# A change to a kernel

A Trainium2 kernel in raw Bass. Each change is traced through the code before it is run; then its result is given, and at the end why.

## The inputs

The reference program's inputs, by name, type and shape:

~~~text
x: float32 [16, 128, 128]
ctx_1024: float32 [16, 128, 128]
L0_xattn_Wq: float32 [128, 128]
L0_xattn_bq: float32 [128]
L0_xattn_Wk: float32 [128, 128]
L0_xattn_bk: float32 [128]
L0_xattn_Wv: float32 [128, 128]
L0_xattn_bv: float32 [128]
L0_xattn_Wo: float32 [128, 128]
L0_xattn_bo: float32 [128]
L0_ffn_Wr: float32 [128, 16]
L0_ffn_Wg: float32 [16, 128, 64]
L0_ffn_Wu: float32 [16, 128, 64]
L0_ffn_Wd: float32 [16, 64, 128]
L0_ffn_Sg: float32 [128, 128]
L0_ffn_Su: float32 [128, 128]
L0_ffn_Sd: float32 [128, 128]
~~~

## The kernel

This version passes the check below. Parts that the changes do not touch are left out, as marked.

~~~python
from contextlib import ExitStack
import numpy as np
import concourse.bass as bass
from concourse import mybir
F32 = mybir.dt.float32
F32R = mybir.dt.float32r
F16 = mybir.dt.float16
BF16 = mybir.dt.bfloat16
ALU = mybir.AluOpType
ACT = mybir.ActivationFunctionType
AX_X = mybir.AxisListType.X
P = 128
H, DH = 16, 8
HG = 4
NHG = H // HG
NB = 2
T = NB * P
E, FE = 16, 64
NCH = E * FE // P + 1
SHARED = NCH - 1
PAIRS = SHARED // 2
EPS = 1e-5
BIAS_A = 1000.0
BIAS_SCALE = 16384.0
SPLIT_SLOPES = 7
SMALL_SLOPES = 4
SROWS = 4 * DH
ZROWS = 96
AROWS = ZROWS + 2
def at_start(i):
    return isinstance(i, int) and i == 0
def slopes():
    hh = np.arange(1, H + 1, dtype=np.float32)
    return np.exp(-np.power(np.float32(5000.0), (hh - 1) / (H - 1) * np.float32(0.8))).astype(np.float32)
def constants():
    i = np.arange(P)
    dist = ((BIAS_A + np.abs(i[:, None] - i[None, :])) / BIAS_SCALE).astype(np.float16)
    feature = np.arange(E * FE).reshape(SHARED, P)
    select = (np.arange(E)[:, None, None] == feature[None] // FE).astype(np.float32)
    return {"c_ident": np.eye(P, dtype=np.float32), "c_dist": dist, "c_select": select}
def xattn_moe_kernel(nc, x, ctxT, wqkvoT, bqk, bv, bo, wgT, wuT, wd, wr, c_ident, c_dist, c_select, out):
    NG = x.shape[1] // NB
# ... lines 43 to 48 left out
    with stack:
        def sb(name, shape, dt=F32):
            return stack.enter_context(nc.sbuf_tensor(name, shape, dt))
        def psum(name, shape):
            return stack.enter_context(nc.psum_tensor(name, shape, F32))
        def sem(name):
            return stack.enter_context(nc.semaphore(name))
        x_all = sb("x_all", [P, NG * NB, P])
        x1_all = sb("x1_all", [P, NG * NB, P])
        wT = sb("wT", [P, 4, P])
# ... lines 59 to 71 left out
        neg_half, eps_sb = sb("neg_half", [P, NB]), sb("eps_sb", [P, NB])
        ctx_all = sb("ctx_all", [P, NG * T])
        ctx_g = sb("ctx_g", [P, T])
        stats1, mv1 = sb("stats1", [P, NB, 6]), sb("mv1", [P, NB, 2])
        ve1, rstd1 = sb("ve1", [P, NB]), sb("rstd1", [P, NB])
        xn, xnT = sb("xn", [P, NB, P]), sb("xnT", [P, T])
        qk_parts = sb("qk_parts", [P, 4, 2, T], F16)
        stacks_sb = sb("stacks_sb", [AROWS, H, 2, T], F16)
        qs, ks = stacks_sb[:, :, 0], stacks_sb[:, :, 1]
        v_aug = sb("v_aug", [P, NB, 2, 4, 32])
        nmax = sb("nmax", [P, NB, H])
        nsplit = sb("nsplit", [P, NB, 2, H], F16)
        nmT = sb("nmT", [2 * H, NB, P], F16)
        probs = sb("probs", [P, NB, H * P])
        pv_sb = sb("pv_sb", [P, 4 * P])
        rden = sb("rden", [P, 4, 4])
        attn, attnT = sb("attn", [P, P]), sb("attnT", [P, P])
        xb = sb("xb", [P, NB, P])
        stats2, mv2 = sb("stats2", [P, NB, 6]), sb("mv2", [P, NB, 2])
        ve2, rstd2 = sb("ve2", [P, NB]), sb("rstd2", [P, NB])
        x2n = sb("x2n", [P, NB, P])
        x2_hi, x2_lo = sb("x2_hi", [P, T], F32R), sb("x2_lo", [P, T], F32R)
        lmax, lsh, le = sb("lmax", [P, NB]), sb("lsh", [P, NB, E]), sb("le", [P, NB, E])
        lsum, lrec = sb("lsum", [P, NB]), sb("lrec", [P, NB])
        pr = sb("pr", [P, NB, E + 8])
        top8, drop8 = sb("top8", [P, NB, 8]), sb("drop8", [P, NB, 8])
        rest = sb("rest", [P, NB, E + 8])
        cw = sb("cw", [P, NB, E])
        cwT = sb("cwT", [E, T])
        select_r = sb("select_r", [E, SHARED, P], F32R)
        cwT_hi, cwT_lo = sb("cwT_hi", [E, T], F32R), sb("cwT_lo", [E, T], F32R)
        crep = sb("crep", [P, NCH - 1, T])
        th, tg = sb("th", [P, 2, T]), sb("tg", [P, 2, T])
        hid = sb("hid", [P, NCH, T])
        carrier, pool_carrier = sb("carrier", [P, 1]), sb("pool_carrier", [P, 2])
        cw_dram = nc.dram_tensor("cw_dram", [NG, E, T], F32, kind="Internal").ap()
        ps_s = [psum("ps_s0", [P, 512]), psum("ps_s1", [P, 512])]
        ps_st = [psum("ps_st0", [P, 512]), psum("ps_st1", [P, 512])]
        ps_pv = psum("ps_pv", [P, 512])
        ps_up = [psum("ps_up0", [P, 2, T]), psum("ps_up1", [P, 2, T])]
        ps_m = psum("ps_m", [P, 512])
        ps_nm = ps_pv[0:2 * H, T:T + P // 2].bitcast(F16)
        ps_qk, ps_v = ps_st[1], ps_s[1][:, 0:T]
        ps_x2T, ps_lg, ps_cwT = ps_st[0][:, 0:T], ps_st[0][:, T:T + NB * E], ps_pv[0:E, 0:T]
        ps_xT = ps_st[0][:, T:2 * T]
        ps_dn, ps_aT, ps_o = ps_m[:, 0:T], ps_m[:, T:T + P], ps_m[:, T + P:2 * T]
        ps_spread = [bank[:, i * T:(i + 1) * T] for bank in (ps_s[0], ps_s[1], ps_st[1], ps_st[0]) for i in range(2)]
        s_x, s_wqkvo, s_small, s_const, s_wg, s_wu, s_wd = (
            sem(n) for n in ("s_x", "s_wqkvo", "s_small", "s_const", "s_wg", "s_wu", "s_wd"))
        s_ctx, s_stack, s_cwd, s_crep, s_out = (sem(n) for n in ("s_ctx", "s_stack", "s_cwd", "s_crep", "s_out"))
        s_nm = [sem("s_nm0"), sem("s_nm1")]
        pool_setup, dve_setup, act_setup = sem("pool_setup"), sem("dve_setup"), sem("act_setup")
        xT_mm, qk_mm, v_mm, s_mm, nm_mm, st_mm, pv_mm, pvT_mm, aT_mm, o_mm, x2T_mm, lg_mm, cwT_mm, up_mm, dn_mm = (
            sem(n) for n in ("xT_mm", "qk_mm", "v_mm", "s_mm", "nm_mm", "st_mm", "pv_mm", "pvT_mm", "aT_mm", "o_mm",
                             "x2T_mm", "lg_mm", "cwT_mm", "up_mm", "dn_mm"))
        xT_sb, qkhi_sb, nm_sb, exp_sb, pvev_sb, aT_sb, x2hi_sb, lexp_sb, cwT_sb, tanh_sb = (
            sem(n) for n in ("xT_sb", "qkhi_sb", "nm_sb", "exp_sb", "pvev_sb", "aT_sb", "x2hi_sb", "lexp_sb", "cwT_sb",
                             "tanh_sb"))
        st1_sb, mv1_sb, xn_sb, qklo_sb, v_sb, max_sb, nh_sb, ns_sb, rden_sb, attn_sb, x1_sb, st2_sb, mv2_sb, x2n_sb = (
            sem(n) for n in ("st1_sb", "mv1_sb", "xn_sb", "qklo_sb", "v_sb", "max_sb", "nh_sb", "ns_sb", "rden_sb",
                             "attn_sb", "x1_sb", "st2_sb", "mv2_sb", "x2n_sb"))
        x2lo_sb, lmax_sb, lsh_sb, route_sb, cw_sb, tg_sb, hid_sb, y_sb = (
            sem(n) for n in ("x2lo_sb", "lmax_sb", "lsh_sb", "route_sb", "cw_sb", "tg_sb", "hid_sb", "y_sb"))
        ve1_sb, rstd1_sb, xb_sb, ve2_sb, rstd2_sb, hc_sb, pairs_sb, ctx_sb = (
            sem(n) for n in ("ve1_sb", "rstd1_sb", "xb_sb", "ve2_sb", "rstd2_sb", "hc_sb", "pairs_sb", "ctx_sb"))
        own = sem("pool_own")
        s_select, select_sb, cwTlo_sb, spread_mm, hw_sb = (
            sem(n) for n in ("s_select", "select_sb", "cwTlo_sb", "spread_mm", "hw_sb"))
        first_pairs = sem("first_pairs")
        stack_pads = sem("stack_pads")
        ROUTE = 6
        def run_steps(eng, step):
            step(0, 1, 2, 3)
            with eng.Fori(0, (NG - 4) // 2) as turn:
                for k in range(1, 3):
                    step(*(turn * 2 + (k + i) for i in range(4)))
            step(NG - 3, NG - 2, NG - 1, None)
            step(NG - 2, NG - 1, None, None)
        block = stack.enter_context(nc.Block())
        @block.sync
        def _(sp):
            def stacks(p):
                if not at_start(p):
                    sp.wait_ge(st_mm, 2 * NHG * p)
                for t in range(4):
                    if at_start(p):
                        sp.wait_ge((qkhi_sb, qklo_sb, first_pairs, first_pairs)[t], (2, 2, 2, 3)[t])
                    sp.dma_start(stacks_sb[DH * t:DH * (t + 1)].rearrange("d h k t -> d h (k t)"),
                                 qk_parts[:, t].rearrange("p k t -> p (k t)")).then_inc(s_stack, 16)
            def shift_rows(a, b):
                sp.wait_ge(nm_sb, 2 * a + b + 1)
                sp.dma_start(qs[ZROWS:AROWS, :, b * P:(b + 1) * P], nmT[:, b, :]).then_inc(s_nm[b], 16)
            def spread_weights(f):
                if not at_start(f):
                    sp.wait_ge(hc_sb, PAIRS * f)
                sp.wait_ge(cwT_sb, f + 1)
                sp.dma_start(cw_dram[f], cwT[:]).then_inc(s_cwd, 16)
                sp.wait_ge(s_cwd, 16 * f + 16)
                for odd in range(2):
                    src = bass.AP(cw_dram.tensor, f * (E * T) + odd * T, [[0, FE], [2 * T, E // 2], [1, T]])
                    sp.dma_start(crep[FE * odd:FE * (odd + 1), :, :], src).then_inc(s_crep, 16)
            def store(f):
                sp.wait_ge(y_sb, f + 1)
                sp.dma_start(out[:, bass.ds(f * NB, NB), :], x1_all[:, bass.ds(f * NB, NB), :]).then_inc(s_out, 16)
            def load_rest():
                sp.wait_ge(s_nm[0], 16)
                sp.wait_ge(s_nm[1], 16)
                sp.dma_start(x_all[:, 2 * NB:, :], x[:, 2 * NB:, :]).then_inc(s_x, 16)
                sp.dma_start(wd_sb[:], wd).then_inc(s_wd, 16)
                sp.dma_start(ctx_all[:, 2 * T:], ctxT[:, 2 * T:]).then_inc(s_ctx, 16)
                sp.dma_start(select[:], c_select).then_inc(s_select, 16)
            def step(f, a, p, q):
                if a is not None:
                    shift_rows(a, 0)
                    shift_rows(a, 1)
                    if at_start(a): load_rest()
                if f is not None:
                    spread_weights(f)
                if f is not None and not at_start(f):
                    store(f - 1)
                if p is not None:
                    stacks(p)
            sp.dma_start(x_all[:, 0:2 * NB, :], x[:, 0:2 * NB, :]).then_inc(s_x, 16)
            sp.dma_start(ident[:], c_ident).then_inc(s_const, 16)
            sp.dma_start(wT[:], wqkvoT).then_inc(s_wqkvo, 16)
            sp.dma_start(bqk_sb[:], bqk).then_inc(s_wqkvo, 16)
            sp.dma_start(ctx_all[:, 0:2 * T], ctxT[:, 0:2 * T]).then_inc(s_ctx, 16)
            sp.dma_start(dist16[:], c_dist).then_inc(s_const, 16)
            sp.dma_start(bv_rep[:], bass.AP(bv.tensor, 0, [[0, P], [1, P]])).then_inc(s_small, 16)
            sp.dma_start(bo_rep[:], bass.AP(bo.tensor, 0, [[0, P], [1, P]])).then_inc(s_small, 16)
            step(None, None, None, 0)
            step(None, None, 0, 1)
            step(None, 0, 1, 2)
            run_steps(sp, step)
            store(NG - 2)
            store(NG - 1)
            sp.wait_ge(s_out, 16 * NG)
        @block.tensor
        def _(pe):
            mm = nc.tensor.matmul
            def keep_clock(n):
                for _ in range(n):
                    nc.tensor.transpose(ps_up[1][:, 0, 0:P], ident[:], ident[:])
            def project_x(p):
                pe.wait_ge(xn_sb, p + 1)
                if at_start(p):
                    pe.wait_ge(s_const, 32)
                for b in range(NB):
                    last = nc.tensor.transpose(ps_xT[:, b * P:(b + 1) * P], xn[:, b, :], ident[:])
                last.then_inc(xT_mm, 1)
            def project_q(p):
                pe.wait_ge(xT_sb, p + 1)
                if at_start(p):
                    pe.wait_ge(dve_setup, 2)
                    pe.wait_ge(s_wqkvo, 32)
                mm(ps_qk[:, 0:T], wT[:, 0, :], xnT[:], start=True, stop=True)
            def project_k(p):
                if at_start(p):
                    pe.wait_ge(s_ctx, 16)
                elif isinstance(p, int) and p == 2:
                    pe.wait_ge(s_ctx, 32)
                mm(ps_qk[:, T:2 * T], wT[:, 1, :], ctx_all[:, bass.ds(p * T, T)], start=True, stop=True).then_inc(qk_mm, 1)
            def project_v(p):
                pe.wait_ge(ctx_sb, p + 1)
                if not at_start(p):
                    pe.wait_ge(max_sb, 2 * NHG * p)
                for b in range(NB):
                    last = mm(ps_v[:, b * P:(b + 1) * P], ctx_g[:, b * P:(b + 1) * P], wT[:, 2, :], start=True, stop=True)
                last.then_inc(v_mm, 1)
            def scores(a, b, g):
                bank, n = ps_s[g % 2], 2 * NHG * a + NHG * b + g
                if b == 0 and g == 0:
                    pe.wait_ge(s_stack, 64 * a + 64)
                    if at_start(a):
                        pe.wait_ge(act_setup, 1)
                        pe.wait_ge(own, 8)
                        pe.wait_ge(stack_pads, 2)
                elif b == 0 and g == 1:
                    pe.wait_ge(v_sb, a + 1)
                else:
                    pe.wait_ge(max_sb, n - 1)
                if g == 0:
                    mm(bank[:], dist16[:], slope_hi[:, 0:HG, :], start=True, stop=False, skip_group_check=True)
                for h in range(HG * g, HG * g + HG):
                    o = (h - HG * g) * P
                    last = mm(bank[:, o:o + P], qs[0:ZROWS, h, b * P:(b + 1) * P], ks[0:ZROWS, h, b * P:(b + 1) * P],
                              start=(g > 0), stop=True, skip_group_check=True)
                last.then_inc(s_mm, 1)
            def shift_T(a, b):
                pe.wait_ge(ns_sb, 2 * a + b + 1)
                if b == 1:
                    pe.wait_ge(nm_sb, 2 * a + 1)
                nc.tensor.transpose(ps_nm, nsplit[:, b, :, :].rearrange("p s h -> p (s h)"), ident16[:]).then_inc(nm_mm, 1)
            def scores_T(a, b, g, f=None, p=None):
                bank = ps_st[g % 2]
                if f is not None:
                    pe.wait_ge(lsh_sb, f + 1)
                if p is not None:
                    pe.wait_ge(qklo_sb, 2 * p + 2)
                if at_start(a) and b == 0:
                    if g >= 2:
                        pe.wait_ge(exp_sb, g - 1)
                else:
                    pe.wait_ge(exp_sb, 2 * NHG * a + NHG * b + g - 1)
                if g == 0:
                    pe.wait_ge(s_nm[b], 16 * a + 16)
                    if at_start(a):
                        pe.wait_ge(act_setup, 2)
                        pe.wait_ge(stack_pads, 3)
                h0, first = HG * g, True
                n_split = min(max(SPLIT_SLOPES - h0, 0), HG)
                n_small = min(max(SPLIT_SLOPES + SMALL_SLOPES - h0, 0), HG) - n_split
                if n_split:
                    for part in (slope_hi, slope_lo):
# ... lines 286 to 299 left out
            def weigh_values(a, b, f=None):
# ... lines 301 to 304 left out
                if f is not None:
                    pe.wait_ge(cwT_sb, f + 1)
                if not (at_start(a) and b == 0):
                    pe.wait_ge(attn_sb, 2 * a + b)
                for r in range(2):
# ... lines 310 to 315 left out
            def values_T(a, b):
                pe.wait_ge(pvev_sb, 2 * a + b + 1)
                for l in range(4):
                    last = nc.tensor.transpose(ps_pv[:, l * P:(l + 1) * P], pv_sb[:, l * P:(l + 1) * P], ident[:])
                last.then_inc(pvT_mm, 1)
            def attention_T(a, b, f):
                pe.wait_ge(attn_sb, 2 * a + b + 1)
                if not (at_start(a) and b == 0):
                    pe.wait_ge(x1_sb, 2 * a + b)
                if f is not None and not at_start(f):
                    pe.wait_ge(y_sb, f)
                nc.tensor.transpose(ps_aT, attn[:], ident[:]).then_inc(aT_mm, 1)
            def project_out(a, b):
                pe.wait_ge(aT_sb, 2 * a + b + 1)
                mm(ps_o, attnT[:], wT[:, 3, :], start=True, stop=True).then_inc(o_mm, 1)
            def expert_in_T(f):
                pe.wait_ge(x2n_sb, NB * f + NB)
                for b in range(NB):
                    last = nc.tensor.transpose(ps_x2T[:, b * P:(b + 1) * P], x2n[:, b, :], ident[:])
                last.then_inc(x2T_mm, 1)
            def router(f):
                for b in range(NB):
                    for n, (u, w) in enumerate(((x2_lo, wr_hi), (x2_hi, wr_lo), (x2_hi, wr_hi))):
                        last = mm(ps_lg[:, b * E:(b + 1) * E], u[:, b * P:(b + 1) * P], w[:], start=(n == 0), stop=(n == 2))
                last.then_inc(lg_mm, 1)
            def weights_T(f, a):
                pe.wait_ge(cw_sb, f + 1)
                if a is not None:
                    pe.wait_ge(nm_sb, 2 * a + 2)
                for b in range(NB):
                    last = nc.tensor.transpose(ps_cwT[:, b * P:(b + 1) * P], cw[:, b, :], ident[:])
                last.then_inc(cwT_mm, 1)
            def up(f, c):
                if c == 0:
                    pe.wait_ge(x2hi_sb, f + 1)
                    if at_start(f):
                        pe.wait_ge(act_setup, 5)
                        pe.wait_ge(dve_setup, 5)
                if not (at_start(f) and c < 2):
                    pe.wait_ge(hid_sb, NCH * f + max(c - 1, 0))
                gate_up = ((wg_hi, wg_lo), (wu_hi, wu_lo))
                for k, weights in enumerate(gate_up):
                    for n, w in enumerate(weights):
                        mm(ps_up[c % 2][:, k, :], w[:, c, :], x2_hi[:], start=(k == 0 and n == 0), stop=False,
                           skip_group_check=True)
                if c == 0:
# ... lines 362 to 365 left out
            def down(f, chunks, out_product=None, weighted_sb=None):
                for c in chunks:
                    if c == 0:
                        if at_start(f):
                            pe.wait_ge(pool_setup, 1)
                        elif out_product is None:
                            pe.wait_ge(y_sb, f)
                        if out_product is not None:
                            pe.wait_ge(x1_sb, 2 * out_product + 2)
                    if c == SHARED:
                        pe.wait_ge(hid_sb, NCH * f + NCH)
                    elif weighted_sb is not None:
                        pe.wait_ge(weighted_sb, c + 1)
                    elif c % 2 == 0:
                        pe.wait_ge(hc_sb, PAIRS * f + c // 2 + 1)
                    for b in range(NB):
                        last = mm(ps_dn[:, b * P:(b + 1) * P], hid[:, c, b * P:(b + 1) * P], wd_sb[:, c, :],
                                  start=(c == 0 and b == 0), stop=(c == SHARED), skip_group_check=True)
                    last.then_inc(dn_mm, 1)
            def step(f, a, p, q):
                fs, as_, ps, qs_ = f is not None, a is not None, p is not None, q is not None
                def late_down(*chunks):
                    if fs and not at_start(f): down(f - 1, chunks, f)
                if as_: scores(a, 0, 0)
                if as_: scores(a, 0, 1)
# ... lines 391 to 431 left out
                if fs: up(f, 6)
                if ps and not at_start(p):
                    pe.wait_ge(pairs_sb, 3 * p)
                if as_:
# ... lines 436 to 444 left out
                if as_:
                    attention_T(a, 1, f)
                if qs_: project_x(q)
                if as_: project_out(a, 1)
            step(None, None, None, 0)
# ... lines 450 to 459 left out
            def spread(*chunks):
                for c in chunks:
                    mm(ps_spread[c], select_r[:, c, :], cwT_hi[:], start=True, stop=False, skip_group_check=True)
                    last = mm(ps_spread[c], select_r[:, c, :], cwT_lo[:], start=False, stop=True, skip_group_check=True)
                last.then_inc(spread_mm, 1)
# ... lines 465 to 493 left out
        def _(act):
            fn = nc.scalar.activation
            def x_T(p):
                act.wait_ge(xT_mm, p + 1)
                fn(xnT[:], ps_xT, ACT.Copy).then_inc(xT_sb, 1)
            def qk_high(p):
                act.wait_ge(qk_mm, p + 1)
                if at_start(p):
                    act.wait_ge(dve_setup, 2)
                else:
                    act.wait_ge(s_stack, 64 * p)
                for k in range(2):
                    fn(qk_parts[:, 0, k, :], ps_qk[:, k * T:(k + 1) * T], ACT.Identity, bias=bqk_sb[:, k:k + 1]).then_inc(qkhi_sb, 1)
            def shift_copy(a, b):
                act.wait_ge(nm_mm, 2 * a + b + 1)
                if not at_start(a):
                    act.wait_ge(s_nm[b], 16 * a)
                fn(nmT[:, b, :], ps_nm, ACT.Copy).then_inc(nm_sb, 1)
            def exponential(a, b, g):
                act.wait_ge(st_mm, 2 * NHG * a + NHG * b + g + 1)
                if g == 0 and not at_start(a):
                    act.wait_ge(pv_mm, 2 * a + b - 1)
                fn(probs[:, b, g * HG * P:(g + 1) * HG * P], ps_st[g % 2][:], ACT.Exp).then_inc(exp_sb, 1)
            def values_copy(a, b):
                act.wait_ge(pv_mm, 2 * a + b + 1)
                if not (at_start(a) and b == 0):
                    act.wait_ge(pvT_mm, 2 * a + b)
                fn(pv_sb[:], ps_pv[:], ACT.Copy).then_inc(pvev_sb, 1)
            def attention_copy(a, b):
                act.wait_ge(aT_mm, 2 * a + b + 1)
                if not (at_start(a) and b == 0):
                    act.wait_ge(o_mm, 2 * a + b)
                fn(attnT[:], ps_aT, ACT.Copy).then_inc(aT_sb, 1)
            def x2_high(f):
                act.wait_ge(x2T_mm, f + 1)
                if not at_start(f):
                    act.wait_ge(up_mm, NCH * f)
                fn(x2_hi[:], ps_x2T, ACT.Copy).then_inc(x2hi_sb, 1)
            def router_exp(f):
                act.wait_ge(lsh_sb, f + 1)
                if not at_start(f):
                    act.wait_ge(route_sb, ROUTE * f)
                fn(le[:], lsh[:], ACT.Exp).then_inc(lexp_sb, 1)
            def weights_copy(f):
                act.wait_ge(cwT_mm, f + 1)
                if not at_start(f):
                    act.wait_ge(s_cwd, 16 * f)
                fn(cwT[:], ps_cwT, ACT.Copy).then_inc(cwT_sb, 1)
            def tanh(f, c):
                act.wait_ge(up_mm, NCH * f + c + 1)
                if not (at_start(f) and c < 2):
                    act.wait_ge(tg_sb, NCH * f + max(c - 1, 0))
                fn(th[:, c % 2, :], ps_up[c % 2][:, 0, :], ACT.Tanh, scale=0.5).then_inc(tanh_sb, 1)
            def up_weights_high():
                act.wait_ge(s_wu, 16)
                fn(wu_hi[:], wu_sb[:], ACT.Copy).then_inc(act_setup, 1)
            def step(f, a, p, q):
                fs, as_, ps, qs_ = f is not None, a is not None, p is not None, q is not None
                if fs: x2_high(f)
                if ps: qk_high(p)
                if fs:
                    tanh(f, 0)
                    tanh(f, 1)
                if as_:
                    shift_copy(a, 0)
                    if at_start(a): up_weights_high()
                if fs:
                    tanh(f, 2)
                    router_exp(f)
                    tanh(f, 3)
                if as_:
                    exponential(a, 0, 0)
                    shift_copy(a, 1)
                    exponential(a, 0, 1)
                if fs: tanh(f, 4)
                if as_: exponential(a, 0, 2)
                if fs: weights_copy(f)
                if as_: exponential(a, 0, 3)
                if fs: tanh(f, 5)
                if as_:
                    exponential(a, 1, 0)
                    values_copy(a, 0)
                    exponential(a, 1, 1)
                    exponential(a, 1, 2)
                    exponential(a, 1, 3)
                if fs: tanh(f, 6)
                if as_: attention_copy(a, 0)
                if fs: tanh(f, 7)
                if as_:
                    values_copy(a, 1)
                    attention_copy(a, 1)
                if qs_: x_T(q)
                if fs: tanh(f, 8)
            nc.scalar.preload_act_table(ACT.Exp)
            act.wait_ge(s_x, 16)
            act.wait_ge(s_ctx, 16)
            step(None, None, None, 0)
            act.dma_start(wg_sb[:], wgT).then_inc(s_wg, 16)
            act.dma_start(wr_sb[:], wr).then_inc(s_wg, 16)
            qk_high(0)
            act.wait_ge(s_const, 32)
            for h in range(SPLIT_SLOPES):
                last = fn(slope_hi[:, h, :], ident[:], ACT.Copy, scale=float(m_hi[h]))
            last.then_inc(act_setup, 1)
            x_T(1)
            for h in range(SPLIT_SLOPES):
                fn(slope_lo[:, h, :], ident[:], ACT.Copy, scale=float(m_lo[h]))
            for j in range(SMALL_SLOPES):
                last = fn(slope_small[:, j, :], ident[:], ACT.Copy, scale=float(m[SPLIT_SLOPES + j]))
            last.then_inc(act_setup, 1)
            act.wait_ge(s_stack, 64)
            act.dma_start(wu_sb[:], wuT).then_inc(s_wu, 16)
            act.wait_ge(s_wg, 32)
            fn(wg_hi[:], wg_sb[:], ACT.Copy).then_inc(act_setup, 1)
            fn(wr_hi[:], wr_sb[:], ACT.Copy).then_inc(act_setup, 1)
            step(None, 0, 1, 2)
            run_steps(act, step)
            f = NG - 1
            act.wait_ge(s_select, 16)
            fn(select_r[:], select[:], ACT.Copy).then_inc(select_sb, 1)
            x2_high(f)
            tanh(f, 0)
            router_exp(f)
            tanh(f, 1)
            tanh(f, 2)
            tanh(f, 3)
            act.wait_ge(cwT_mm, f + 1)
            fn(cwT_hi[:], ps_cwT, ACT.Copy).then_inc(cwT_sb, 1)
            for c in range(4, NCH):
                tanh(f, c)
        @block.vector
        def _(dve):
            v = nc.vector
            def carry_wait():
                v.memset(carrier[:], 0.0)
            def norm1_stats(p):
                if at_start(p):
                    dve.wait_ge(s_x, 16)
                elif isinstance(p, int) and p == 2:
                    dve.wait_ge(s_x, 32)
                for b in range(NB):
                    v.bn_stats(stats1[:, b, :], x_all[:, p * NB + b, :]).then_inc(st1_sb, 1)
            def norm1_mean(p):
                dve.wait_ge(st1_sb, NB * p + NB)
                if not at_start(p):
                    dve.wait_ge(ve1_sb, p)
                carry_wait()
                for b in range(NB):
                    v.bn_aggr(mv1[:, b, :], stats1[:, b, :]).then_inc(mv1_sb, 1)
            def norm1(p):
                dve.wait_ge(rstd1_sb, p + 1)
                dve.wait_ge(mv1_sb, NB * p + NB)
                if not at_start(p):
                    dve.wait_ge(xT_mm, p)
                for b in range(NB):
                    last = v.tensor_scalar(xn[:, b, :], x_all[:, p * NB + b, :], mv1[:, b, 0:1], rstd1[:, b:b + 1],
                                           ALU.subtract, ALU.mult)
                last.then_inc(xn_sb, 1)
            def qk_low(p, k):
                dve.wait_ge(qkhi_sb, 2 * p + 2)
                if not at_start(p):
                    dve.wait_ge(s_stack, 64 * p)
                v.scalar_tensor_tensor(out=qk_parts[:, 1, k, :], in0=ps_qk[:, k * T:(k + 1) * T], scalar=bqk_sb[:, k:k + 1],
                                       in1=qk_parts[:, 0, k, :], op0=ALU.add, op1=ALU.subtract).then_inc(qklo_sb, 1)
            def pair_first_parts():
                dve.wait_ge(qklo_sb, 2)
                v.tensor_copy(qk_parts[:, 2:4, 1, :], qk_parts[:, 0:2, 1, :]).then_inc(first_pairs, 1)
                for i in range(2):
                    v.tensor_copy(qk_parts[:, 2 + i, 0, :], qk_parts[:, 1 - i, 0, :]).then_inc(first_pairs, 1)
            def values(p):
                dve.wait_ge(v_mm, p + 1)
                if at_start(p):
                    dve.wait_ge(s_small, 32)
                else:
                    dve.wait_ge(pv_mm, 2 * p)
                for b in range(NB):
                    for r, (h0, n) in enumerate(((0, 3), (12, 1))):
                        w = n * DH
                        src = ps_v[:, b * P + h0 * DH:b * P + h0 * DH + 4 * w].rearrange("p (c w) -> p c w", c=4)
                        bias = bv_rep[:, h0 * DH:h0 * DH + 4 * w].rearrange("p (c w) -> p c w", c=4)
                        last = v.tensor_tensor(v_aug[:, b, r, :, 0:w], src, bias, ALU.add)
                last.then_inc(v_sb, 1)
            def row_max(a, b, g):
                dve.wait_ge(s_mm, 2 * NHG * a + NHG * b + g + 1)
                v.tensor_reduce(nmax[:, b, HG * g:HG * g + HG], ps_s[g % 2][:].rearrange("p (h j) -> p h j", h=HG), AX_X, ALU.max,
                                negate=True).then_inc(max_sb, 1)
            def max_high(a, b):
                dve.wait_ge(max_sb, 2 * NHG * a + NHG * (b + 1))
                v.tensor_copy(nsplit[:, b, 0, :], nmax[:, b, :]).then_inc(nh_sb, 1)
            def max_low(a, b):
                dve.wait_ge(nh_sb, 2 * a + b + 1)
                v.tensor_tensor(nsplit[:, b, 1, :], nmax[:, b, :], nsplit[:, b, 0, :], ALU.subtract).then_inc(ns_sb, 1)
            def row_sums(a, b):
                dve.wait_ge(pvT_mm, 2 * a + b + 1)
                row = ps_pv[:].ap[0]
                v.reciprocal(rden[:], bass.AP(ps_pv, 24, [list(row), [P, 4], [32, 4]])).then_inc(rden_sb, 1)
            def normalise(a, b):
                row = ps_pv[:].ap[0]
                dve.wait_ge(rden_sb, 2 * a + b + 1)
                if not (at_start(a) and b == 0):
                    dve.wait_ge(aT_mm, 2 * a + b)
                v.tensor_tensor(attn[:, 0:96].rearrange("p (c l d) -> p l c d", c=4, l=3),
                                bass.AP(ps_pv, 0, [list(row), [P + DH, 3], [32, 4], [1, DH]]),
                                rden[:, 0:3, :].unsqueeze(3).to_broadcast([P, 3, 4, DH]), ALU.mult)
                v.tensor_tensor(attn[:, 96:128].rearrange("p (c d) -> p c d", c=4),
                                bass.AP(ps_pv, 3 * P, [list(row), [32, 4], [1, DH]]),
                                rden[:, 3, :].unsqueeze(2).to_broadcast([P, 4, DH]), ALU.mult).then_inc(attn_sb, 1)
            def residual1(a, b):
                dve.wait_ge(o_mm, 2 * a + b + 1)
                dve.wait_ge(xb_sb, a + 1)
                v.tensor_tensor(x1_all[:, a * NB + b, :], ps_o, xb[:, b, :], ALU.add).then_inc(x1_sb, 1)
            def norm2_stats(a, b):
                dve.wait_ge(x1_sb, 2 * a + b + 1)
                carry_wait()
                v.bn_stats(stats2[:, b, :], x1_all[:, a * NB + b, :]).then_inc(st2_sb, 1)
            def norm2_mean(a, b):
                dve.wait_ge(st2_sb, 2 * a + b + 1)
                if not at_start(a):
                    dve.wait_ge(ve2_sb, 2 * a + b - 1)
                carry_wait()
                v.bn_aggr(mv2[:, b, :], stats2[:, b, :]).then_inc(mv2_sb, 1)
            def norm2(a, b):
                dve.wait_ge(rstd2_sb, 2 * a + b + 1)
                dve.wait_ge(mv2_sb, 2 * a + b + 1)
                if not at_start(a):
                    dve.wait_ge(x2T_mm, a)
                v.tensor_scalar(x2n[:, b, :], x1_all[:, a * NB + b, :], mv2[:, b, 0:1], rstd2[:, b:b + 1],
                                ALU.subtract, ALU.mult).then_inc(x2n_sb, 1)
            def x2_low(f):
                dve.wait_ge(x2hi_sb, f + 1)
                if not at_start(f):
                    dve.wait_ge(up_mm, NCH * f)
                v.tensor_tensor(x2_lo[:], ps_x2T, x2_hi[:].bitcast(F32), ALU.subtract).then_inc(x2lo_sb, 1)
            logits = ps_lg.rearrange("p (b e) -> p b e", b=NB)
            def router_max(f):
                dve.wait_ge(lg_mm, f + 1)
                v.tensor_reduce(lmax[:], logits, AX_X, ALU.max).then_inc(lmax_sb, 1)
            def router_shift(f):
                if not at_start(f):
                    dve.wait_ge(lexp_sb, f)
                dve.wait_ge(lmax_sb, f + 1)
                v.tensor_tensor(lsh[:], logits, lmax[:].unsqueeze(2).to_broadcast([P, NB, E]), ALU.subtract).then_inc(lsh_sb, 1)
            def route(f, i):
                if i == 0:
                    dve.wait_ge(lexp_sb, f + 1)
                else:
                    dve.wait_ge(route_sb, ROUTE * f + i)
                if i == 0:
                    last = v.tensor_reduce(lsum[:], le[:], AX_X, ALU.add)
                elif i == 1:
                    last = v.reciprocal(lrec[:], lsum[:])
                elif i == 2:
                    last = v.tensor_tensor(pr[:, :, 0:E], le[:], lrec[:].unsqueeze(2).to_broadcast([P, NB, E]), ALU.mult)
                elif i == 3:
                    carry_wait()
                    for b in range(NB):
                        last = v.max(top8[:, b, :], pr[:, b, 0:E])
                elif i == 4:
                    last = v.tensor_copy(drop8[:, :, 0:2], top8[:, :, 0:2])
                elif i == 5:
                    carry_wait()
                    for b in range(NB):
                        last = v.match_replace(rest[:, b, :], drop8[:, b, :], pr[:, b, :], 0.0)
                else:
                    if not at_start(f):
                        dve.wait_ge(cwT_mm, f)
                    v.tensor_tensor(cw[:], pr[:, :, 0:E], rest[:, :, 0:E], ALU.subtract).then_inc(cw_sb, 1)
                    return
                last.then_inc(route_sb, 1)
            def gate(f, c):
                dve.wait_ge(tanh_sb, NCH * f + c + 1)
                v.scalar_tensor_tensor(out=tg[:, c % 2, :], in0=th[:, c % 2, :], scalar=1.0, in1=ps_up[c % 2][:, 0, :],
                                       op0=ALU.add, op1=ALU.mult).then_inc(tg_sb, 1)
            def hidden(f, c):
                dve.wait_ge(tg_sb, NCH * f + c + 1)
                v.tensor_tensor(hid[:, c, :], tg[:, c % 2, :], ps_up[c % 2][:, 1, :], ALU.mult).then_inc(hid_sb, 1)
            def residual2(f):
                dve.wait_ge(dn_mm, NCH * f + NCH)
                x1 = x1_all[:, bass.ds(f * NB, NB), :]
                v.tensor_tensor(x1, ps_dn.rearrange("p (b d) -> p b d", b=NB), x1, ALU.add).then_inc(y_sb, 1)
            def weights_low():
                dve.wait_ge(act_setup, 5)
                v.tensor_tensor(wg_lo[:], wg_sb[:], wg_hi[:].bitcast(F32), ALU.subtract).then_inc(dve_setup, 1)
                v.tensor_tensor(wu_lo[:], wu_sb[:], wu_hi[:].bitcast(F32), ALU.subtract).then_inc(dve_setup, 1)
                v.tensor_tensor(wr_lo[:], wr_sb[:], wr_hi[:].bitcast(F32), ALU.subtract).then_inc(dve_setup, 1)
            def step(f, a, p, q):
                fs, as_, ps, qs_ = f is not None, a is not None, p is not None, q is not None
                late = fs and not at_start(f)
                if as_: row_max(a, 0, 0)
                if late: gate(f - 1, 8)
                if fs: norm2(f, 1)
                if late: hidden(f - 1, 8)
                if as_:
                    row_max(a, 0, 1)
                    row_max(a, 0, 2)
                if fs: x2_low(f)
                if as_:
                    row_max(a, 0, 3)
                    max_high(a, 0)
                if fs: gate(f, 0)
                if as_: max_low(a, 0)
                if fs: hidden(f, 0)
                if as_: row_max(a, 1, 0)
                if fs: gate(f, 1)
                if as_: row_max(a, 1, 1)
                if fs:
                    hidden(f, 1)
                    router_max(f)
                if as_: row_max(a, 1, 2)
                if fs: router_shift(f)
                if ps: qk_low(p, 0)
                if fs: gate(f, 2)
                if ps:
                    qk_low(p, 1)
                if fs: hidden(f, 2)
                if as_: row_max(a, 1, 3)
                if fs: route(f, 0)
                if as_: max_high(a, 1)
                if fs: route(f, 1)
                if as_: max_low(a, 1)
                if fs:
                    route(f, 2)
                    gate(f, 3)
                    route(f, 3)
                    hidden(f, 3)
                    route(f, 4)
                if as_ and at_start(a): weights_low()
                if qs_: norm1_stats(q)
                if fs:
                    route(f, 5)
                    route(f, 6)
                    gate(f, 4)
                if qs_: norm1_mean(q)
                if fs:
                    hidden(f, 4)
                    if late: residual2(f - 1)
                    gate(f, 5)
                if qs_: norm1(q)
                if fs: hidden(f, 5)
                if as_:
                    row_sums(a, 0)
                    normalise(a, 0)
                if fs:
                    gate(f, 6)
                    hidden(f, 6)
                if fs: gate(f, 7)
                if as_: residual1(a, 0)
                if fs: hidden(f, 7)
                if as_:
                    norm2_stats(a, 0)
                    row_sums(a, 1)
                    norm2_mean(a, 0)
                    normalise(a, 1)
                if ps: values(p)
                if as_:
                    norm2(a, 0)
                    residual1(a, 1)
                    norm2_stats(a, 1)
                    norm2_mean(a, 1)
            v.memset(stacks_sb[2 * SROWS:ZROWS, 0:H // 2].bitcast(F32), 0.0).then_inc(stack_pads, 1)
            step(None, None, None, 0)
            dve.wait_ge(s_wqkvo, 32)
            v.tensor_scalar(wT[:, 0, :], wT[:, 0, :], q_scale, None, ALU.mult).then_inc(dve_setup, 1)
            v.tensor_scalar(bqk_sb[:, 0:1], bqk_sb[:, 0:1], q_scale, None, ALU.mult).then_inc(dve_setup, 1)
            v.memset(stacks_sb[2 * SROWS:ZROWS, H // 2:].bitcast(F32), 0.0).then_inc(stack_pads, 1)
            norm1_stats(1)
            norm1_mean(1)
            qk_low(0, 0)
            qk_low(0, 1)
            pair_first_parts()
            norm1(1)
            v.memset(ks[ZROWS:AROWS].bitcast(F32), two_ones).then_inc(stack_pads, 1)
            values(0)
            step(None, 0, 1, 2)
            run_steps(dve, step)
            f = NG - 1
            def weigh_chunk(c):
                dve.wait_ge(spread_mm, c // 2 + 1)
                dve.wait_ge(hid_sb, NCH * f + c + 1)
                v.tensor_tensor(hid[:, c, :], hid[:, c, :], ps_spread[c], ALU.mult).then_inc(hw_sb, 1)
            gate(f - 1, 8)
            norm2(f, 1)
            hidden(f - 1, 8)
            x2_low(f)
            gate(f, 0)
            router_max(f)
            hidden(f, 0)
            router_shift(f)
            gate(f, 1)
            route(f, 0)
            hidden(f, 1)
            for i in range(1, 4):
                route(f, i)
            gate(f, 2)
# ... lines 888 to 892 left out
            hidden(f, 3)
            dve.wait_ge(cwT_sb, f + 1)
            v.tensor_tensor(cwT_lo[:], ps_cwT, cwT_hi[:].bitcast(F32), ALU.subtract).then_inc(cwTlo_sb, 1)
            gate(f, 4)
            hidden(f, 4)
            weigh_chunk(0)
            gate(f, 5)
            residual2(f - 1)
            hidden(f, 5)
            weigh_chunk(1)
            gate(f, 6)
            weigh_chunk(2)
            hidden(f, 6)
            weigh_chunk(3)
            gate(f, 7)
            weigh_chunk(4)
            hidden(f, 7)
            weigh_chunk(5)
            gate(f, 8)
            weigh_chunk(6)
            hidden(f, 8)
            weigh_chunk(7)
            residual2(f)
        @block.gpsimd
        def _(pool):
            g = nc.gpsimd
            def carry_wait(place):
                g.tensor_tensor(pool_carrier[:, place:place + 1], neg_half[:, 0:1], neg_half[:, 0:1], ALU.add)
            def inverse_deviation1(q):
                pool.wait_ge(mv1_sb, NB * q + NB)
                g.tensor_tensor(ve1[:], mv1[:, :, 1], eps_sb[:], ALU.add).then_inc(ve1_sb, 1)
                pool.wait_ge(ve1_sb, q + 1)
                if not at_start(q):
                    pool.wait_ge(xn_sb, q)
                g.tensor_tensor(rstd1[:], ve1[:], neg_half[:], ALU.pow).then_inc(rstd1_sb, 1)
            def inverse_deviation2(a, b):
                pool.wait_ge(mv2_sb, 2 * a + b + 1)
                g.tensor_tensor(ve2[:, b:b + 1], mv2[:, b, 1:2], eps_sb[:, b:b + 1], ALU.add).then_inc(ve2_sb, 1)
                pool.wait_ge(ve2_sb, 2 * a + b + 1)
                if not at_start(a):
                    pool.wait_ge(x2n_sb, 2 * a + b - 1)
                g.tensor_tensor(rstd2[:, b:b + 1], ve2[:, b:b + 1], neg_half[:, b:b + 1], ALU.pow).then_inc(rstd2_sb, 1)
            def add_bo(a):
                if at_start(a):
                    pool.wait_ge(s_small, 32)
                    pool.wait_ge(s_x, 16)
                else:
                    if isinstance(a, int) and a == 2:
                        pool.wait_ge(s_x, 32)
                    pool.wait_ge(x1_sb, 2 * a)
                for b in range(NB):
                    last = g.tensor_tensor(xb[:, b, :], x_all[:, a * NB + b, :], bo_rep[:], ALU.add)
                last.then_inc(xb_sb, 1)
            def copy_ctx(p):
                if at_start(p):
                    pool.wait_ge(s_ctx, 16)
                else:
                    if isinstance(p, int) and p == 2:
                        pool.wait_ge(s_ctx, 32)
                    pool.wait_ge(v_mm, p)
                carry_wait(0)
                g.tensor_copy(ctx_g[:], ctx_all[:, bass.ds(p * T, T)]).then_inc(ctx_sb, 1)
            def pair_parts(p):
                pool.wait_ge(qkhi_sb, 2 * p + 2)
                pool.wait_ge(qklo_sb, 2 * p + 2)
                pool.wait_ge(s_stack, 64 * p)
                carry_wait(1)
                g.tensor_copy(qk_parts[:, 2:4, 1, :], qk_parts[:, 0:2, 1, :]).then_inc(pairs_sb, 1)
                for i in range(2):
                    g.tensor_copy(qk_parts[:, 2 + i, 0, :], qk_parts[:, 1 - i, 0, :]).then_inc(pairs_sb, 1)
            def weigh_experts(f, pair):
                if pair == 0:
                    pool.wait_ge(s_crep, 32 * f + 32)
                pool.wait_ge(hid_sb, NCH * f + 2 * pair + 2)
                h2, c2 = hid[:, 2 * pair:2 * pair + 2, :], crep[:, 2 * pair:2 * pair + 2, :]
                g.tensor_tensor(h2, h2, c2, ALU.mult).then_inc(hc_sb, 1)
            def step(f, a, p, q):
                if f is not None and not at_start(f):
                    for pair in range(1, PAIRS):
                        weigh_experts(f - 1, pair)
                if p is not None and not at_start(p):
                    pair_parts(p)
                if q is not None:
                    inverse_deviation1(q)
                if a is not None:
                    add_bo(a)
                if p is not None:
                    copy_ctx(p)
                if f is not None:
                    weigh_experts(f, 0)
                if a is not None:
                    inverse_deviation2(a, 0)
                    if p is None:
                        for pair in range(1, PAIRS - 1):
                            weigh_experts(f, pair)
                    inverse_deviation2(a, 1)
# ... lines 989 to 1002 left out
            inverse_deviation1(1)
            pool.wait_ge(s_const, 32)
            pool.wait_ge(rstd1_sb, 2)
            g.tensor_copy(ident16[:], ident[:]).then_inc(own, 1)
            pool.wait_ge(own, 8)
            step(None, 0, 1, 2)
            pool.wait_ge(rstd2_sb, 2)
            pool.wait_ge(s_wd, 16)
            g.tensor_scalar(wd_sb[:], wd_sb[:], 0.5, None, ALU.mult).then_inc(pool_setup, 1)
            pool.wait_ge(pool_setup, 1)
            run_steps(pool, step)
            weigh_experts(NG - 2, PAIRS - 1)
def kernel(x, ctx_1024, L0_xattn_Wq, L0_xattn_bq, L0_xattn_Wk, L0_xattn_bk, L0_xattn_Wv, L0_xattn_bv, L0_xattn_Wo,
# ... lines 1016 to 1019 left out
    def rows(a):
        return np.ascontiguousarray(a)
    def by_dim(w):
        return np.asarray(w).reshape(H, DH, -1).transpose(2, 1, 0).reshape(P, P)
    x, ctx = np.asarray(x), np.asarray(ctx_1024)
    B = x.shape[0]
    arrays = {
        "x": rows(x.transpose(1, 0, 2)),
        "ctxT": rows(ctx.transpose(2, 0, 1).reshape(P, B * P)),
        "wqkvoT": rows(np.stack([by_dim(L0_xattn_Wq), by_dim(L0_xattn_Wk), np.asarray(L0_xattn_Wv).T,
                                 np.asarray(L0_xattn_Wo).T], axis=1)),
# ... lines 1031 to 1042 left out
    aps = {n: nc.dram_tensor(f"in_{n}", a.shape, mybir.dt.from_np(a.dtype), kind="ExternalInput").ap()
           for n, a in arrays.items()}
    out = nc.dram_tensor("out_y", (P, B, P), F32, kind="ExternalOutput").ap()
# ... lines 1046 to 1049 left out
~~~

## The check

Each version is built for the chip and then run in the instruction-level simulator with its race detector on. The run must end, and the outputs must be finite and agree with the reference within bounds. A version can fail by a data race, a semaphore race, a deadlock, NaN or inf, wrong values, a read of memory that it has not written, or a refusal by the build. The simulator fills memory that was never written with NaN and refuses most reads of bytes that still belong to an earlier tile. The race detector takes semaphore waits and drains, with what follows from them, as order. Queue order serves between TensorE's matmuls and transposes, except in the row-tile case below; on another engine it does not order a compute instruction's write after an earlier compute instruction's read, whatever the distance. It also counts as data races, when nothing orders them, two engines on one PSUM bank and 32-partition quadrant, reads included; two matmuls from different row tiles of one tiling mode into one bank and quadrant; and two Pool instructions in which different Q7 cores both read or both write the same 16 partitions, the cores being counted from each operand's start partition. A wait on an engine's compute instruction covers its earlier compute instructions. Most reads of SBUF or PSUM bytes last written under another tensor's name are refused, padding included.

## Change 1, to the kernel above

~~~diff
--- before.py
+++ after.py
@@ -173,18 +173,22 @@
             def store(f):
                 sp.wait_ge(y_sb, f + 1)
                 sp.dma_start(out[:, bass.ds(f * NB, NB), :], x1_all[:, bass.ds(f * NB, NB), :]).then_inc(s_out, 16)
-            def load_rest():
+            def load_more():
                 sp.wait_ge(s_nm[0], 16)
                 sp.wait_ge(s_nm[1], 16)
-                sp.dma_start(x_all[:, 2 * NB:, :], x[:, 2 * NB:, :]).then_inc(s_x, 16)
+                sp.dma_start(x_all[:, 2 * NB:4 * NB, :], x[:, 2 * NB:4 * NB, :]).then_inc(s_x, 16)
+                sp.dma_start(ctx_all[:, 2 * T:4 * T], ctxT[:, 2 * T:4 * T]).then_inc(s_ctx, 16)
+            def load_rest():
+                sp.wait_ge(s_stack, 128)
                 sp.dma_start(wd_sb[:], wd).then_inc(s_wd, 16)
-                sp.dma_start(ctx_all[:, 2 * T:], ctxT[:, 2 * T:]).then_inc(s_ctx, 16)
+                sp.dma_start(ctx_all[:, 4 * T:], ctxT[:, 4 * T:]).then_inc(s_ctx, 16)
+                sp.dma_start(x_all[:, 4 * NB:, :], x[:, 4 * NB:, :]).then_inc(s_x, 16)
                 sp.dma_start(select[:], c_select).then_inc(s_select, 16)
             def step(f, a, p, q):
                 if a is not None:
                     shift_rows(a, 0)
                     shift_rows(a, 1)
-                    if at_start(a): load_rest()
+                    if at_start(a): load_more()
                 if f is not None:
                     spread_weights(f)
                 if f is not None and not at_start(f):
@@ -202,6 +206,7 @@
             step(None, None, None, 0)
             step(None, None, 0, 1)
             step(None, 0, 1, 2)
+            load_rest()
             run_steps(sp, step)
             store(NG - 2)
             store(NG - 1)
@@ -235,6 +240,8 @@
                 pe.wait_ge(ctx_sb, p + 1)
                 if not at_start(p):
                     pe.wait_ge(max_sb, 2 * NHG * p)
+                if isinstance(p, int) and p == 2:
+                    pe.wait_ge(s_ctx, 48)
                 for b in range(NB):
                     last = mm(ps_v[:, b * P:(b + 1) * P], ctx_g[:, b * P:(b + 1) * P], wT[:, 2, :], start=True, stop=True)
                 last.then_inc(v_mm, 1)
@@ -629,8 +636,8 @@
             def norm1_stats(p):
                 if at_start(p):
                     dve.wait_ge(s_x, 16)
-                elif isinstance(p, int) and p == 2:
-                    dve.wait_ge(s_x, 32)
+                elif isinstance(p, int) and p >= 2:
+                    dve.wait_ge(s_x, 16 * p)
                 for b in range(NB):
                     v.bn_stats(stats1[:, b, :], x_all[:, p * NB + b, :]).then_inc(st1_sb, 1)
             def norm1_mean(p):
@@ -818,26 +825,31 @@
                     hidden(f, 3)
                     route(f, 4)
                 if as_ and at_start(a): weights_low()
-                if qs_: norm1_stats(q)
+                if qs_ and fs: norm1_stats(q)
                 if fs:
                     route(f, 5)
                     route(f, 6)
                     gate(f, 4)
-                if qs_: norm1_mean(q)
+                if qs_ and fs: norm1_mean(q)
                 if fs:
                     hidden(f, 4)
                     if late: residual2(f - 1)
                     gate(f, 5)
-                if qs_: norm1(q)
+                if qs_ and fs: norm1(q)
                 if fs: hidden(f, 5)
                 if as_:
                     row_sums(a, 0)
                     normalise(a, 0)
+                if qs_ and not fs:
+                    norm1_stats(q)
+                    norm1_mean(q)
+                    if as_: residual1(a, 0)
+                    norm1(q)
                 if fs:
                     gate(f, 6)
                     hidden(f, 6)
                 if fs: gate(f, 7)
-                if as_: residual1(a, 0)
+                if as_ and not (qs_ and not fs): residual1(a, 0)
                 if fs: hidden(f, 7)
                 if as_:
                     norm2_stats(a, 0)
@@ -937,8 +949,6 @@
                     pool.wait_ge(s_small, 32)
                     pool.wait_ge(s_x, 16)
                 else:
-                    if isinstance(a, int) and a == 2:
-                        pool.wait_ge(s_x, 32)
                     pool.wait_ge(x1_sb, 2 * a)
                 for b in range(NB):
                     last = g.tensor_tensor(xb[:, b, :], x_all[:, a * NB + b, :], bo_rep[:], ALU.add)
~~~

### Trace

1. Hunks in order.
 - sync: `load_rest` splits. `load_more` (after `s_nm` 16/16) loads x blocks 4..7 on `s_x` and ctx columns 2T..4T on `s_ctx`. The new `load_rest` waits `s_stack` 128, then loads wd, ctx 4T.., x 4*NB.. and select.
 - sync: `load_rest()` is called after `step(None, 0, 1, 2)`, before `run_steps`.
 - tensor: `project_v(2)` gains a wait for `s_ctx` 48.
 - vector: `norm1_stats` waits `s_x` 16*p for integer p >= 2, so 32 and 48.
 - vector: in a step with q but no f, norm1 work moves behind `normalise(a, 0)`, with `residual1(a, 0)` before `norm1(q)`.
 - - gpsimd: `add_bo` loses its branch with an `s_x` 32 wait for integer a == 2.

2. Increment totals. `s_x` gets +16 from the first load, `load_more` and `load_rest`, so 48. `s_ctx` also reaches 48. Each wait target can be reached: `norm1_stats(2)` 32, `norm1_stats(3)` 48, `project_k(2)` and `copy_ctx(2)` 32, `project_v(2)` 48. Shapes agree: 4*NB = 8 blocks, and 4T columns cover p = 2 and p = 3. Source and destination slices match in every new DMA.

3. Does every x reader come after its bytes? `norm1_stats(2)` reads blocks 4 and 5 after 32. `norm1_stats(3)`, in `step(0, 1, 2, 3)`, waits 48, and this covers all x. In the loop q = turn*2 + 4 and up is not an integer, so nothing is waited there, but DVE has already passed 48. `add_bo(2)` waits `x1_sb` 4, which is `residual1(1, 1)`, issued on DVE after the 48 wait of the same step. A wait for `s_x` 32 is covered there if the counts mean what they say.

4. ctx readers. `copy_ctx(3)` waits `v_mm` 3, which comes from `project_v(2)` behind `s_ctx` 48. Later `copy_ctx` calls follow on. For p >= 3, `project_k` is reached on PE in later steps, and its queue has by then passed the 48 wait. `project_k(2)` and `copy_ctx(2)` read columns 2T..3T, owned by `load_more`, after only 32.

5. Vector move in `step(None, 0, 1, 2)`. The order becomes `row_sums(0,0)`, `normalise(0,0)`, `norm1_stats(2)`, `norm1_mean(2)`, `residual1(0,0)`, `norm1(2)`. Pool's `inverse_deviation1(2)` waits `mv1_sb` 6 and then `add_bo(0)` gives `xb_sb` 1. `residual1(0,0)` waits that, and the mean is already issued before it, so this chain does not close on itself. `rstd1_sb` 3 is then free for `norm1(2)`.
 `norm1_mean` overwrites `mv1` after `ve1_sb` 2, and the previous `norm1(1)` readers are earlier DVE work, covered by its `st1_sb` 6 wait. The `xn` writes wait `xT_mm` 2, as before.

6. Can the move deadlock? Pool issues `copy_ctx(1)` after `inverse_deviation1(2)`, and PE's `project_v(1)` waits `ctx_sb` 2. If `project_v(1)` stood before `values_T(0,0)` on PE, then `pvT_mm` 1, `row_sums`, `norm1_mean(2)` and `ctx_sb` 2 would form a cycle. The call's place is in the left-out part of `step`, so this stays unsettled and is not counted. With the call after `values_T(0,0)` the chain runs forward.

7. Is the second `s_ctx` load finished before the third is issued? SP issues the second in `load_more`, then runs `stacks(1)`, which waits `st_mm` 8 and issues four DMAs, then waits `s_stack` 128. That count is made only of the eight stack DMAs. They move `qk_parts`, built for p = 0 and 1 from x blocks 0..3 and ctx columns 0..2T, all from the first loads.
 The Trainium skill's DMA page states that completion is not FIFO per issuing engine, so a finished stack DMA, with 8 destination partitions and so k = 8, says nothing about the share of the earlier k = 16 ctx load on the other 8 engines.

8. Does a consumer's wait reach SP indirectly? To order the two loads, some instruction that passed `s_ctx` 32 would have to precede `st_mm` 8 or the stack DMAs. The 32 waits are in `project_k(2)` and `copy_ctx(2)`. `ps_qk` is `ps_st[1]`, which `scores_T(0, 1, 3)` writes, and its product for p = 2 must survive until `qk_high(2)` in the next step; so `project_k(2)` belongs after the product that makes `st_mm` 8. `copy_ctx(2)` comes after `pair_parts(2)`, which itself waits `s_stack` 128. Neither can come before SP's `s_stack` wait is met. The two loads have no order.

9. What the 32 wait then means. The first load's 16 has arrived (`project_k(0)` waited it). With the second and third loads both in flight, the remaining 16 can come from either: the third's increments, or part of each. The Trainium skill's DMA page warns of exactly this with two DMAs sharing one semaphore, since early engine completions of the later one fill the count. `project_k(2)` and `copy_ctx(2)` could then read columns 2T..3T before they land. The wait has more than one set of increments that can meet it. The new 48 in `project_v(2)` comes after `copy_ctx(2)` has read, because it also waits `ctx_sb` 3, so it does not repair the earlier read.

10. The same question for `s_x`. DVE waits 32 at `norm1_stats(2)`. If `project_v(1)` precedes `scores_T(0,1,3)`, then `st_mm` 8 follows that wait through `mv1_sb` 6 and `ctx_sb` 2; otherwise the third load can be issued before it. The left-out order decides this one. `s_ctx` does not depend on it.

11. Did the old code have this? There the second load on each semaphore was issued after `s_nm` 16, itself downstream of the `s_x` 16 and `s_ctx` 16 waits, and there was no third. So each threshold had one possible source. The two `s_const`, `s_small` and `s_wqkvo` loads are waited only at their full 32, which one load alone cannot reach.

12. The remaining loads. The wd load's first user, Pool, waits `s_wd` 16; `select` is read after `s_select` 16. Each has one increment, so both close.

13. Weighing. The firm fault is the `s_ctx` 32 wait at p = 2, open to the increments of two unordered DMAs; the `s_x` one is conditional, and the deadlock rests on an unseen call. Stale reads follow from the first, but the ambiguous wait is the root. The forecast is a semaphore race. The remaining doubt is whether the detector credits order among DMAs of one queue.

Verdict before the run: it fails with a semaphore race (chance of passing: 17 in 100).

### Result

The version failed with a semaphore race.

~~~text
SemaphoreRace: SP (I-84) increments semaphore 100:s_x from 32 to 48 and is not ordered after DVE (I-2741)'s wait for it >= 32, which can be met by SP (I-74) (incremented it to 32) and also by this update: on hardware the wait may pass after either.
~~~

## Trying a fix

Step 10 names this race: DVE (I-2741) waits `s_x` >= 32, I-74 is `load_more`, I-84 is `load_rest`. Step 9 gives its `s_ctx` twin. `load_rest` must follow both second completions; two waits there also protect every consumer of 32.

~~~diff
--- before.py
+++ after.py
@@ -181,4 +181,6 @@
             def load_rest():
                 sp.wait_ge(s_stack, 128)
+                sp.wait_ge(s_x, 32)
+                sp.wait_ge(s_ctx, 32)
                 sp.dma_start(wd_sb[:], wd).then_inc(s_wd, 16)
                 sp.dma_start(ctx_all[:, 4 * T:], ctxT[:, 4 * T:]).then_inc(s_ctx, 16)
~~~

Before the third loads are issued, only two loads can raise either semaphore, so 32 means that both are complete. The third increments then follow everything that a wait for 32 counts. The new waits depend only on DMAs already issued, so they add no cycle, and the totals stay 48. What remains is a hidden fault, chiefly the left-out place of `project_v(1)` against `values_T(0, 0)` from step 6. Chance of passing: 87 in 100.

The patched version passed the check.

The run confirms that the patched version passes; it was not run on a chip. The patch cures the fault and gives up the overlap of the third loads with the second ones. It also holds back the `wd` and `select` loads, which share neither semaphore; the two waits could stand after the `wd` DMA. The sentence "`load_rest` must follow both second completions" is stricter than the rule: only the third `x` and `ctx` loads need the order, and placing each after the consumers' waits for 32 would serve as well. The `s_ctx` wait was not tested alone, and the pass removes the forecast's doubt about `project_v(1)`.

## Why change 1 failed

The deciding rule comes from the message and agrees with the Trainium skill's DMA page: two DMAs in flight on one semaphore can fill each other's count.

Before the change there was no third load, and the second was issued after `s_nm`, when the first loads' increments had arrived, so 16 and 32 each had one source.

On a chip, early increments of the third load could let `bn_stats` read x blocks 4 and 5 before they land.

The trace in hindsight. The forecast of a semaphore race was right. Steps 7, 9 and 11 hold and decided it.

The trace put `s_ctx` first and left `s_x` open in step 10. The message reports `s_x`, so the order that step 10 made conditional is absent. The `s_ctx` race itself was not reported.

Step 8's "Neither can come before SP's `s_stack` wait is met" is supported for `copy_ctx(2)` through `pair_parts(2)` (64 * 2 = 128), but for `project_k(2)` only `st_mm` 8 was argued. Its call is left out, as are those behind steps 4, 6 and 10.

The patched version keeps the moved norm1 code and passes, so step 6's deadlock doubt falls.

To carry over. When one load is split into several on the same semaphore, check for each wait at an intermediate count that the next load cannot be issued until that wait has passed, or until the increments that it counts have all arrived. If it can, make the issuing engine wait for that count first, or give that load its own semaphore.
